# Per-batch rank-8 update: masked full-height matmuls replaced by 32-row matmuls over four PSUM banks, with rows spread by GpSimd DMAs

A Trainium2 kernel in raw Bass, reviewed for correctness before it was run.

## The reference

~~~python
import numpy as np
import jax
import jax.numpy as jnp
def _softmax(x, axis=-1):
    return jax.nn.softmax(x, axis=axis)
def _gelu(x):
    return jax.nn.gelu(x, approximate=True)
def _silu(x):
    return jax.nn.silu(x)
def _sigmoid(x):
    return jax.nn.sigmoid(x)
def _layernorm(x, axis=-1, eps=1e-05):
    m = jnp.mean(x, axis=axis, keepdims=True)
    v = jnp.var(x, axis=axis, keepdims=True)
    return (x - m) / jnp.sqrt(v + eps)
def _scatter_add(tgt, idx, src, axis=0):
    return tgt.at[idx].add(src)
def _segment_sum(src, seg, n):
    return jax.ops.segment_sum(src, seg, n)
kernel_name = 'mk_cond_resid_d2_seqx_r2_cde14d'
def setup_inputs(seed: int=0):
    np.random.seed(seed)
    _w = jnp.asarray
    def _rec_inputs():
        import jax
        import jax.numpy as jnp
        _rk = jax.random.key(seed)
        x = -0.0002928 + 1 * jax.random.normal(jax.random.fold_in(_rk, 1), (8, 1024, 512), jnp.float32)
        _lenS = 1024 - jax.random.randint(jax.random.fold_in(_rk, 7), (8,), 0, max(1, 1024 // 4) + 1, jnp.int32)
        _lenS2 = 1024 - jax.random.randint(jax.random.fold_in(_rk, 8), (8,), 0, max(1, 1024 // 4) + 1, jnp.int32)
        cond_1024 = -0.00356592 + 0.997978 * jax.random.normal(jax.random.fold_in(_rk, 11), (8, 512), jnp.float32)
        return (x, cond_1024)
    x, cond_1024 = _rec_inputs()
    def _L0_cond_setup():
        import jax, jax.numpy as jnp
        import numpy as np
        B, T, D = (128, 32, 512)
        ADA, INTER, RANK = (512, 512, 8)
        LN_EPS = 1e-05
        def _layernorm(x, g, b):
            mu = jnp.mean(x, axis=-1, keepdims=True)
            var = jnp.var(x, axis=-1, keepdims=True)
            return (x - mu) * jax.lax.rsqrt(var + LN_EPS) * g + b
        key = jax.random.key(seed)
        ks = jax.random.split(key, 9)
        return {'x': jax.random.normal(ks[0], (B, T, D), dtype=jnp.float32), 'ada_emb': jax.random.normal(ks[1], (B, ADA), dtype=jnp.float32), 'base_layer': jax.random.normal(ks[2], (D, D), dtype=jnp.float32), 'w1': jax.random.normal(ks[3], (ADA, INTER), dtype=jnp.float32) * 0.02, 'b1': jnp.zeros((INTER,), dtype=jnp.float32), 'w2': jax.random.normal(ks[4], (INTER, 2 * D * RANK), dtype=jnp.float32) * 0.02, 'b2': jnp.zeros((2 * D * RANK,), dtype=jnp.float32), 'ln_g': jnp.ones((ADA,), dtype=jnp.float32), 'ln_b': jnp.zeros((ADA,), dtype=jnp.float32)}
    _L0_cond_all = _L0_cond_setup()
    _L0_cond_in = {k: v for k, v in _L0_cond_all.items() if k in ('base_layer', 'w1', 'b1', 'w2', 'b2', 'ln_g', 'ln_b')}
    del _L0_cond_all
    def _L1_cond_setup():
        import jax, jax.numpy as jnp
        import numpy as np
        IN_FEATURES = 512
        OUT_FEATURES = 512
        BATCH = 32
        SEQ = 512
        EPS = 1e-08
        key = jax.random.key(seed)
        k1, k2, k3 = jax.random.split(key, 3)
        Efou = jax.random.normal(k1, (BATCH, SEQ, IN_FEATURES), dtype=jnp.float32)
        y = jax.random.normal(k2, (BATCH, IN_FEATURES), dtype=jnp.float32)
        weight = jax.random.normal(k3, (IN_FEATURES, OUT_FEATURES), dtype=jnp.float32)
        return {'Efou': Efou, 'y': y, 'weight': weight}
    _L1_cond_all = _L1_cond_setup()
    _L1_cond_in = {k: v for k, v in _L1_cond_all.items() if k in ('weight',)}
    del _L1_cond_all
    return {'x': x, 'cond_1024': cond_1024, 'L0_cond_base_layer': _L0_cond_in['base_layer'], 'L0_cond_w1': _L0_cond_in['w1'], 'L0_cond_b1': _L0_cond_in['b1'], 'L0_cond_w2': _L0_cond_in['w2'], 'L0_cond_b2': _L0_cond_in['b2'], 'L0_cond_ln_g': _L0_cond_in['ln_g'], 'L0_cond_ln_b': _L0_cond_in['ln_b'], 'L1_cond_weight': _L1_cond_in['weight']}
def reference(x, cond_1024, L0_cond_base_layer, L0_cond_w1, L0_cond_b1, L0_cond_w2, L0_cond_b2, L0_cond_ln_g, L0_cond_ln_b, L1_cond_weight):
    import jax
    import jax.numpy as jnp
    def _L0_cond_ref(x, ada_emb, base_layer, w1, b1, w2, b2, ln_g, ln_b):
        import jax, jax.numpy as jnp
        import numpy as np
        B, T, D = (128, 32, 512)
        ADA, INTER, RANK = (512, 512, 8)
        LN_EPS = 1e-05
        def _layernorm(x, g, b):
            mu = jnp.mean(x, axis=-1, keepdims=True)
            var = jnp.var(x, axis=-1, keepdims=True)
            return (x - mu) * jax.lax.rsqrt(var + LN_EPS) * g + b
        b, t, d = x.shape
        ae = _layernorm(ada_emb, ln_g, ln_b)
        h = jax.nn.gelu(ae @ w1 + b1, approximate=False)
        xw = h @ w2 + b2
        x_a, x_b = jnp.split(xw, 2, axis=-1)
        x_a = x_a.reshape(b, d, RANK)
        x_b = x_b.reshape(b, d, RANK)
        layer = base_layer[None, :, :] + jnp.einsum('bdr,bkr->bdk', x_a, x_b)
        out = jnp.einsum('btc,bco->bto', x, layer)
        return x + out
    def _L1_cond_ref(Efou, y, weight):
        import jax, jax.numpy as jnp
        import numpy as np
        IN_FEATURES = 512
        OUT_FEATURES = 512
        BATCH = 32
        SEQ = 512
        EPS = 1e-08
        scale = 1.0 / np.sqrt(np.float32(weight.shape[0]))
        ys = y * scale
        d = jax.lax.rsqrt(jnp.einsum('bi,io->bo', ys * ys, weight * weight) + EPS)
        out = jnp.einsum('bsi,io->bso', Efou * ys[:, None, :], weight) * d[:, None, :]
        return out
    x = x + _L0_cond_ref(x, cond_1024, L0_cond_base_layer, L0_cond_w1, L0_cond_b1, L0_cond_w2, L0_cond_b2, L0_cond_ln_g, L0_cond_ln_b)
    x = x + _L1_cond_ref(x, cond_1024, L1_cond_weight)
    return x
_drawn_inputs = setup_inputs
def setup_inputs(seed=0):
    import zlib
    import numpy as np
    out = dict(_drawn_inputs(seed))
    spreads = {'L0_cond_b1': (0.0, 0.465),
     'L0_cond_b2': (0.0, 0.1),
     'L0_cond_ln_g': (1.0, 0.6),
     'L0_cond_ln_b': (0.0, 0.8)}
    factors = {}
    for name, (base, spread) in spreads.items():
        noise = np.random.default_rng([zlib.crc32(name.encode()), seed]).standard_normal(out[name].shape)
        drawn = base * np.exp(spread * noise) if base else spread * noise
        out[name] = jnp.asarray(drawn.astype(out[name].dtype))
    for name, factor in factors.items():
        out[name] = (out[name] * factor).astype(out[name].dtype)
    return out
~~~

## The kernel before

This version passed the check below.

Parts that the change does not touch are left out, as marked.

~~~python
from contextlib import ExitStack
import concourse.bass as bass
from concourse import mybir
ALU = mybir.AluOpType
ACT = mybir.ActivationFunctionType
F32 = mybir.dt.float32
F32R = mybir.dt.float32r
P = 128
B = 8
T = 1024
D = 512
RANK = 8
KC = D // P
HALVES = 2
TH = T // HALVES
UNITS = 16
STORED = 5
BANKS = 4
RTMP = 2
LN_EPS = 1e-5
D_EPS = 1e-8
YS_SCALE = float(D) ** -0.5
STREAMS = 5
PAIRS = 8
ORDER = (1, 2, 3, 4, 0, 5, 6, 7)
W2_AFTER = {(1, 0): 3, (1, 2): 3, (2, 0): 3, (2, 2): 3, (3, 0): 2, (3, 1): 1, (3, 2): 1}
def cond_residual_kernel(nc, xT, condp, w0T, w0n, w1n, wm, w2u, b2q, out):
    ctx = ExitStack()
    with ctx:
        def sb(name, shape, dt=F32):
            return ctx.enter_context(nc.sbuf_tensor(name, shape, dt))
        def sem(name):
            return ctx.enter_context(nc.semaphore(name))
        base = sb("base", [P, STORED, KC, D])
        w0s = sb("w0s", [P, 2, KC, D], F32R)
        qs = sb("qs", [P, 2, 2, KC, D], F32R)
        rs = sb("rs", [P, KC, 2, D], F32R)
        w1s = sb("w1s", [P, KC, D])
        rtmp = sb("rtmp", [P, RTMP, D])
        stream = sb("stream", [P, 4, KC, D])
        xr = sb("xr", [P, 2, 2, TH])
        xs = sb("xs", [P, HALVES, 2, KC, TH], F32R)
        asq = sb("asq", [P, 2, D], F32R)
        csq = sb("csq", [P, 2, D], F32R)
        amk = sb("amk", [P, 2, D], F32R)
        ysb = sb("ysb", [P, KC, 64])
        dib = sb("dib", [P, KC, 64])
        ones = sb("ones", [P, P])
        ident = sb("ident", [P, P])
        sel2 = sb("sel2", [16, P])
        eye4 = sb("eye4", [P, 4, 4])
        sel3 = sb("sel3", [P, 32, 4])
        mask = sb("mask", [P, 2, 4])
        cond_prm = sb("cond_prm", [P, KC * B + 3 * KC])
        ys = sb("ys", [P, B, KC])
        dts = sb("dts", [P, B, KC])
        dinv = sb("dinv", [P, B, KC])
        lns = sb("lns", [P, 16, KC * B])
        cond = cond_prm[:, 0:KC * B].rearrange("p (k b) -> p k b", k=KC)
        prm = cond_prm[:, KC * B:].rearrange("p (i k) -> p i k", i=3)
        wms, w1sq, w0raw = base[:, 2], base[:, 3], base[:, 4]
        ysq, ae = [base[:, 1, 2, i * P:(i + 1) * P].rearrange("p (k c) -> p k c", k=KC) for i in range(2)]
        d2_rows, h_rows = base[:, 1, 2, 2 * P:3 * P], base[:, 1, 2, 3 * P:4 * P]
        b2s = base[0:16, 1, 3, :]
        hz = base[:, 3, 0, :].rearrange("p (u k r b) -> p u k r b", u=4, k=KC, r=4)
        d_spread = base[:, 3, 3, :].rearrange("p (k n) -> p k n", k=KC)
        w0nat = base[:, 4]
        asp, csp = qs[:, 1, 0, 0], qs[:, 1, 0, 1]
        perm = qs[:, 1, 0, 2].rearrange("p (o m) -> p o m", o=4)
        pairs = stream[:].rearrange("p s (q o) n -> p (s q) o n", q=2)
        streams = [stream[:, i] for i in range(4)] + [xr[:].rearrange("p c k n -> p (c k) n")]
        ab, ct, c_part = stream[:, 0, 0], stream[0:64, 0, 1], stream[0:64, 0, 2]
        tiles = [ctx.enter_context(nc.psum_tensor(f"tile{i}", [P, D], F32)) for i in range(BANKS)]
        acc2 = ctx.enter_context(nc.psum_tensor("acc2", [P, D], F32))
        spare = ctx.enter_context(nc.psum_tensor("spare", [P, D], F32))
        aux = [ctx.enter_context(nc.psum_tensor(f"aux{i}", [P, D], F32)) for i in range(2)]
        cond_loaded = sem("cond_loaded")
        w1_loaded = [sem(f"w1_loaded{i}") for i in range(KC)]
        w0_loaded = [sem(f"w0_loaded{i}") for i in range(KC)]
        w0n_loaded = sem("w0n_loaded")
        wm_loaded = sem("wm_loaded")
        b2_loaded = sem("b2_loaded")
        w2_loaded = [sem(f"w2_loaded{i}") for i in range(STREAMS)]
        x_loaded = [sem(f"x_loaded{i}") for i in range(2)]
        stored = [sem(f"stored{i}") for i in range(PAIRS)]
        consts_ready = sem("consts_ready")
        pool_step = sem("pool_step")
        mask_ready = sem("mask_ready")
        ys_ready = sem("ys_ready")
        w1sq_ready = sem("w1sq_ready")
        ysq_ready = sem("ysq_ready")
        d2_done = sem("d2_done")
        d2_copied = sem("d2_copied")
        d2_turned = sem("d2_turned")
        sum_done = sem("sum_done")
        ln_step = sem("ln_step")
        ln_root = sem("ln_root")
# ... lines 98 to 103 left out
        spread_done = sem("spread_done")
        first_fixed = sem("first_fixed")
        ae_ready = sem("ae_ready")
        h_done = sem("h_done")
# ... lines 108 to 112 left out
        acc2_steps = sem("acc2_steps")
        r_used = sem("r_used")
        r_scaled = sem("r_scaled")
        r_eyed = sem("r_eyed")
        r_hi = sem("r_hi")
        r_lo = sem("r_lo")
        tile_done = sem("tile_done")
        bank_free = sem("bank_free")
        perm_ready = sem("perm_ready")
        perm_done = sem("perm_done")
        squared = sem("squared")
        ab_ready = sem("ab_ready")
        a_hi = sem("a_hi")
        a_lo = sem("a_lo")
        amk_ready = sem("amk_ready")
        bt_done = sem("bt_done")
        cols_ready = sem("cols_ready")
        c_done = sem("c_done")
        c_halved = sem("c_halved")
        c_step = sem("c_step")
        c_hi = sem("c_hi")
        c_lo = sem("c_lo")
        ac_done = sem("ac_done")
        p_summed = sem("p_summed")
        p_hi = sem("p_hi")
        p_lo = sem("p_lo")
        x_hi = sem("x_hi")
        x_lo = sem("x_lo")
        EARLY = STORED * KC
        def main_tile(b, h, o):
            return EARLY + (b * HALVES + h) * KC + o
        def x_unit(b, h, cp):
            return (b * HALVES + h) * 2 + cp
        def keep(b, cc):
            return (b - 1) * KC + cc + 1
        def rs_free(engine, b, kc):
            if b == 0:
                return
            if b > STORED:
                engine.wait_ge(r_used, 3 * b)
            elif kc < KC - 1:
                engine.wait_ge(r_used, 3 * (b - 1) + kc + 1)
            else:
                engine.wait_ge(tile_done, b * KC)
        block = ctx.enter_context(nc.Block())
        @block.sync
        def _(sp):
            def load_w2(unit):
                at = unit % STREAMS
# ... lines 162 to 192 left out
                    if b + 1 < B:
                        for cp in range(2):
                            load_x(b + 1, h, cp)
            for i in range(PAIRS):
                sp.wait_ge(stored[i], 16 * (B * KC // PAIRS + (i == PAIRS - 1)))
        @block.gpsimd
        def _(pool):
            nc.gpsimd.memset(ones[:], 1.0).then_inc(pool_step, 1)
            nc.gpsimd.memset(base[:, 1, 2, 0:2 * P], 0.0).then_inc(pool_step, 1)
            nc.gpsimd.memset(sel3[:], 0.0).then_inc(pool_step, 1)
            nc.gpsimd.memset(eye4[:], 0.0).then_inc(pool_step, 1)
            pool.wait_ge(pool_step, 4)
            nc.gpsimd.affine_select(out=ident[:], in_=ones[:], compare_op=ALU.is_equal, fill=0.0, base=0,
                                    pattern=[[-1, P]], channel_multiplier=1).then_inc(consts_ready, 1)
            nc.gpsimd.affine_select(out=sel3[:], in_=sel3[:], compare_op=ALU.not_equal, fill=1.0, base=0,
                                    pattern=[[-4, 32], [-1, 4]], channel_multiplier=1).then_inc(consts_ready, 1)
            nc.gpsimd.affine_select(out=eye4[:], in_=eye4[:], compare_op=ALU.not_equal, fill=1.0, base=0,
                                    pattern=[[-1, 4], [1, 4]], channel_multiplier=0).then_inc(consts_ready, 1)
            nc.gpsimd.affine_select(out=sel2[:], in_=ones[0:16, :], compare_op=ALU.is_ge, fill=0.0, base=0,
                                    pattern=[[1, P]], channel_multiplier=-8).then_inc(pool_step, 1)
            pool.wait_ge(pool_step, 5)
            nc.gpsimd.affine_select(out=sel2[:], in_=sel2[:], compare_op=ALU.is_ge, fill=0.0, base=7,
                                    pattern=[[-1, P]], channel_multiplier=8).then_inc(consts_ready, 1)
            pool.wait_ge(consts_ready, 4)
            for c in range(2):
                for g in range(2):
                    for q in range(2):
                        src = ident[:, q * 64:(q + 1) * 64].rearrange("p (r b) -> p r b", b=B)[:, :, 4 * g:4 * g + 4]
                        dst = perm[:, 2 * c + g].rearrange("p (u v r b) -> p u v r b", u=2, v=2, b=4)
                        for i in range(2):
                            at = dst[:, q, i] if c else dst[:, i, q]
                            nc.gpsimd.tensor_copy(at, src).then_inc(perm_ready, 1)
            pool.wait_ge(mask_ready, 1)
            for b in range(B):
                if b < 4:
                    pool.wait_ge(squared, 1)
                else:
                    pool.wait_ge(squared, 2)
                if b == 2:
                    pool.wait_ge(tile_done, EARLY)
                elif b > 2:
                    pool.wait_ge(ac_done, keep(b - 2, KC - 1))
                nc.gpsimd.tensor_scalar(amk[:, b % 2], asq[:, b // 4].bitcast(F32), mask[:, 0, b % 4:b % 4 + 1], None,
                                        ALU.mult).then_inc(amk_ready, 1)
        @block.scalar
        def _(act):
            act.wait_ge(pool_step, 1)
            nc.scalar.activation(lns[:, 15, 0:1], ones[:, 0:1], ACT.Sqrt)
            def w0_high(kc):
                act.wait_ge(w0_eyed, kc + 1)
                nc.scalar.copy(w0s[:, 0, kc], w0raw[:, kc]).then_inc(w0_hi, 1)
            def r_high(b, kc):
                act.wait_ge(r_eyed, b * KC + kc + 1)
                rs_free(act, b, kc)
                nc.scalar.copy(rs[:, kc, 0], rtmp[:, kc % RTMP]).then_inc(r_hi, 1)
            def evacuate_base(b, chunks=range(KC)):
                for cc in chunks:
                    act.wait_ge(tile_done, b * KC + cc + 1)
                    nc.scalar.copy(base[:, b, cc, :], tiles[cc][:]).then_inc(bank_free, 1)
            def w1_square(kc):
                act.wait_ge(w1_loaded[kc], 16)
                nc.scalar.activation(w1sq[:, kc], w1s[:, kc], ACT.Square).then_inc(w1sq_ready, 1)
            w1_square(0)
            w0_high(0)
            r_high(0, 0)
            act.wait_ge(ln_step, 5)
            nc.scalar.activation(lns[:, 12, 0:B], lns[:, 2, 0:B], ACT.Sqrt).then_inc(ln_root, 1)
            w1_square(1)
# ... lines 261 to 267 left out
            r_high(0, 3)
            act.wait_ge(d2_done, 1)
            nc.scalar.copy(d2_rows, aux[1][:, 0:P]).then_inc(d2_copied, 1)
            act.wait_ge(d_step, 1)
            nc.scalar.activation(lns[:, 4], lns[:, 3], ACT.Sqrt).then_inc(d_root, 1)
            nc.scalar.activation(lns[:, 15, 0:1], ones[:, 0:1], ACT.Gelu)
            act.wait_ge(h_done, 1)
            nc.scalar.copy(h_rows, aux[1][:, P:2 * P]).then_inc(h_copied, 1)
            r_high(1, 0)
            r_high(1, 1)
            act.wait_ge(z_ready, 1)
            nc.scalar.activation(lns[:, 15], lns[:, 11], ACT.Gelu).then_inc(h_ready, 1)
            r_high(1, 2)
# ... lines 281 to 289 left out
            def x_high(b, h, cp):
                act.wait_ge(x_loaded[cp], 16 * (b * HALVES + h + 1))
                if b > 0:
                    act.wait_ge(tile_done, main_tile(b - 1, h, KC - 1) + 1)
                nc.scalar.copy(xs[:, h, 0, 2 * cp:2 * cp + 2, :], xr[:, cp]).then_inc(x_hi, 1)
            def squared_rows(to, g, bank, n):
                act.wait_ge(perm_done, n)
                nc.scalar.copy(to[:, g], bank[:]).then_inc(squared, 1)
            def q_high(b, cc):
                if b == 0:
                    act.wait_ge(tile_done, EARLY - KC + cc + 1)
                    src = tiles[cc][:]
                elif b < STORED:
                    act.wait_ge(p_summed, keep(b, cc))
                    src = base[:, b - 1, cc, :]
                else:
                    act.wait_ge(ac_done, keep(b, cc))
                    src = aux[cc % 2][:]
                if b >= 2:
                    act.wait_ge(tile_done, main_tile(b - 2, 1, KC - 1) + 1)
                nc.scalar.copy(qs[:, b % 2, 0, cc], src).then_inc(p_hi, 1)
            act.wait_ge(ab_ready, 1)
            act.wait_ge(perm_ready, 16)
            nc.scalar.copy(asp[0:64, :], ab[64:128, :]).then_inc(a_hi, 1)
            nc.scalar.copy(asp[64:128, :], ab[64:128, :]).then_inc(a_hi, 1)
            evacuate_base(3)
            r_high(4, 3)
            act.wait_ge(c_done, 1)
            nc.scalar.copy(c_part, aux[1][64:128, :]).then_inc(c_halved, 1)
            act.wait_ge(c_step, 1)
            nc.scalar.copy(csp[0:64, :], ct).then_inc(c_hi, 1)
            squared_rows(asq, 0, acc2, 1)
            squared_rows(asq, 1, aux[0], 2)
            squared_rows(csq, 0, acc2, 3)
            squared_rows(csq, 1, aux[0], 4)
            x_high(0, 0, 0)
# ... lines 326 to 328 left out
            def evacuate_out(b, h, o):
                n = main_tile(b, h, o)
                m = (b * HALVES + h) * 2 + o // 2
                act.wait_ge(tile_done, n + 1)
                if o % 2 == 0 and m >= PAIRS:
                    act.wait_ge(stored[m % PAIRS], 16 * (m // PAIRS))
                nc.scalar.activation(pairs[:, m % PAIRS, o % 2], tiles[n % BANKS][:], ACT.Copy,
                                     scale=dts[:, b, o:o + 1]).then_inc(bank_free, 1)
                alone = m == B * KC - 1
                if o % 2 == 1 or alone:
                    part = slice(o % 2, o % 2 + 1) if alone else slice(0, 2)
                    act.wait_ge(bank_free, n + 1 - KC)
                    nc.scalar.dma_start(out[b, h, o // 2, :, part],
                                        pairs[:, m % PAIRS, part]).then_inc(stored[m % PAIRS], 16)
# ... lines 343 to 368 left out
        def _(dve):
# ... lines 370 to 392 left out
            nc.vector.tensor_scalar(ys[:].rearrange("p b k -> p k b"), cond, YS_SCALE, None,
                                    ALU.mult).then_inc(ys_ready, 1)
            dve.wait_ge(ys_ready, 1)
            dve.wait_ge(pool_step, 2)
            nc.vector.tensor_tensor(ysq[:, :, 0:B], ys[:].rearrange("p b k -> p k b"),
                                    ys[:].rearrange("p b k -> p k b"), ALU.mult).then_inc(ysq_ready, 1)
            dve.wait_ge(sum_done, 1)
            step(nc.vector.tensor_scalar(row(0, B), aux[0][:, 0:B], 1.0 / D, None, ALU.mult))
            step(nc.vector.tensor_tensor(by_chunk(1), cond, over_chunks(0), ALU.subtract))
            nc.vector.tensor_tensor(row(5), row(1), row(1), ALU.mult).then_inc(ln_step, 1)
            small[0] += 1
            dve.wait_ge(ln_step, small[0])
            nc.vector.tensor_reduce(over_partitions(13), row(5).rearrange("p (k b) -> p b k", k=KC),
                                    mybir.AxisListType.X, ALU.add).then_inc(sum_done, 1)
            def add_two(kc):
                dve.wait_ge(w0_loaded[kc], 16)
                blk = w0raw[:, kc, kc * P:(kc + 1) * P]
                nc.vector.scalar_tensor_tensor(blk, ident[:], 2.0, blk, ALU.mult, ALU.add).then_inc(w0_eyed, 1)
            def w0_low(kc):
                dve.wait_ge(w0_hi, kc + 1)
                nc.vector.tensor_tensor(w0s[:, 1, kc], w0raw[:, kc], w0s[:, 0, kc].bitcast(F32),
                                        ALU.subtract).then_inc(w0_lo, 1)
            def r_scale(b, kc):
# ... lines 416 to 426 left out
                nc.vector.scalar_tensor_tensor(blk, ident[:], dinv[:, ORDER[b], kc:kc + 1], blk, ALU.mult,
                                               ALU.add).then_inc(r_eyed, 1)
            def r_low(b, kc):
                dve.wait_ge(r_hi, b * KC + kc + 1)
                nc.vector.tensor_tensor(rs[:, kc, 1], rtmp[:, kc % RTMP], rs[:, kc, 0].bitcast(F32),
                                        ALU.subtract).then_inc(r_lo, 1)
            def r_build(b):
# ... lines 434 to 440 left out
                r_low(b, 3)
            dve.wait_ge(consts_ready, 1)
            add_two(0)
            dve.wait_ge(w1_loaded[0], 16)
# ... lines 445 to 464 left out
            nc.vector.tensor_tensor(ae[:, :, 0:B], by_chunk(9), prm[:, 2].to_broadcast([P, KC, B]),
                                    ALU.add).then_inc(ae_ready, 1)
            w0_low(2)
            r_low(0, 2)
# ... lines 469 to 476 left out
            d_next(nc.vector.reciprocal(row(6), row(4)))
            d_next(nc.vector.scalar_tensor_tensor(row(7), row(6), -0.5, row(3), ALU.mult, ALU.mult))
            d_next(nc.vector.tensor_tensor(row(8), row(7), row(6), ALU.mult))
            d_next(nc.vector.scalar_tensor_tensor(dts[:].rearrange("p b k -> p k b"), by_chunk(8), 1.5, by_chunk(6),
                                                  ALU.add, ALU.mult))
            d_next(nc.vector.tensor_tensor(dinv[:].rearrange("p b k -> p k b"),
                                           dts[:].rearrange("p b k -> p k b"), by_chunk(3), ALU.mult))
            r_scale(1, 0)
            r_scale(1, 1)
            r_low(1, 0)
            r_scale(1, 2)
            r_low(1, 1)
            dve.wait_ge(h_turned, 1)
            nc.vector.tensor_tensor(by_chunk(11), turned(2), prm[:, 0].to_broadcast([P, KC, B]),
                                    ALU.add).then_inc(z_ready, 1)
            dve.wait_ge(h_ready, 1)
            dve.wait_ge(consts_ready, 4)
            for u in range(4):
                nc.vector.tensor_tensor(hz[:, u], lns[:, 15].rearrange("p (k o b) -> p k o b", k=KC, o=1)
                                        .to_broadcast([P, KC, 4, B]),
                                        eye4[:, u].rearrange("p (o r c) -> p o r c", o=1, c=1)
                                        .to_broadcast([P, KC, 4, B]), ALU.mult).then_inc(hz_ready, 1)
            r_scale(1, 3)
            r_low(1, 2)
            r_low(1, 3)
            for kc in range(KC):
                nc.vector.tensor_scalar(d_spread[:, kc], ident[:], dinv[:, ORDER[0], kc:kc + 1], None,
                                        ALU.mult).then_inc(spread_ready, 1)
            nc.vector.tensor_reduce(mask[:, 0], sel3[:].rearrange("p q b -> p b q"), mybir.AxisListType.X,
                                    ALU.add).then_inc(mask_ready, 1)
            r_build(2)
            r_build(3)
            r_scale(4, 0)
            r_scale(4, 1)
            r_low(4, 0)
            r_scale(4, 2)
            r_low(4, 1)
            r_scale(4, 3)
            def fix_first(cc):
                dve.wait_ge(w0n_loaded, 16)
                blk = w0nat[:, cc, cc * P:(cc + 1) * P]
                nc.vector.scalar_tensor_tensor(blk, ident[:], 2.0, blk, ALU.mult, ALU.add).then_inc(first_fixed, 1)
                dve.wait_ge(first_fixed, 3 * cc + 1)
                dve.wait_ge(spread_done, 1)
                nc.vector.tensor_tensor(w0nat[:, cc], spare[:], w0nat[:, cc], ALU.mult).then_inc(first_fixed, 1)
                dve.wait_ge(first_fixed, 3 * cc + 2)
                dve.wait_ge(bank_free, cc + 1)
                nc.vector.tensor_tensor(base[:, 0, cc], base[:, 0, cc], w0nat[:, cc], ALU.add).then_inc(first_fixed, 1)
            def x_low(b, h, cp):
                dve.wait_ge(x_hi, x_unit(b, h, cp) + 1)
# ... lines 527 to 534 left out
            dve.wait_ge(acc2_steps, UNITS + 1)
            nc.vector.tensor_copy(ab, acc2[:]).then_inc(ab_ready, 1)
            r_low(4, 2)
            dve.wait_ge(a_hi, 2)
# ... lines 539 to 542 left out
            columns(dib, dinv).then_inc(cols_ready, 1)
            fix_first(0)
            r_low(4, 3)
            dve.wait_ge(c_halved, 1)
            nc.vector.tensor_tensor(ct, aux[1][0:64, :], c_part, ALU.add).then_inc(c_step, 1)
            dve.wait_ge(c_hi, 1)
            nc.vector.tensor_tensor(csp[64:128, :], ct, csp[0:64, :].bitcast(F32), ALU.subtract).then_inc(c_lo, 1)
            fix_first(1)
            x_low(0, 0, 0)
            x_low(0, 0, 1)
            def p_sum(b, cc):
                if b == ORDER[0]:
                    if cc >= 2:
                        fix_first(cc)
                    dve.wait_ge(first_fixed, 3 * cc + 3)
                dve.wait_ge(ac_done, keep(b, cc))
                dve.wait_ge(bank_free, keep(b, cc))
                nc.vector.tensor_tensor(base[:, b - 1, cc, :], aux[cc % 2][:], base[:, b - 1, cc, :],
                                        ALU.add).then_inc(p_summed, 1)
            def q_low(b, cc):
                dve.wait_ge(p_hi, b * KC + cc + 1)
                src = tiles[cc][:] if b == 0 else base[:, b - 1, cc, :] if b < STORED else aux[cc % 2][:]
                nc.vector.tensor_tensor(qs[:, b % 2, 1, cc], src, qs[:, b % 2, 0, cc].bitcast(F32),
                                        ALU.subtract).then_inc(p_lo, 1)
            for cc in range(KC):
                q_low(0, cc)
            for b in range(B):
                for cp in range(2):
                    x_low(b, 1, cp)
                if b + 1 < STORED:
                    for cc in range(KC):
                        p_sum(b + 1, cc)
                elif b + 1 < B:
                    r_build(b + 1)
                    for cc in range(KC):
                        q_low(b + 1, cc)
                if b + 1 < B:
                    for cp in range(2):
                        x_low(b + 1, 0, cp)
                        if b + 1 < STORED:
                            q_low(b + 1, 2 * cp)
                            q_low(b + 1, 2 * cp + 1)
        @block.tensor
        def _(pe):
            pe.wait_ge(pool_step, 1)
            def warm_up(n):
                for _ in range(n):
                    nc.tensor.matmul(tiles[BANKS - 1][:, 0:P], ones[:], ones[:], start=True, stop=True)
            def narrow(at, small, wide, ready=None):
                for kc in range(KC):
                    if ready:
# ... lines 594 to 600 left out
            pe.wait_ge(ln_step, 1)
            nc.tensor.matmul(aux[0][:, 0:B], ones[:], lns[:, 14, 0:B], start=True, stop=True).then_inc(sum_done, 1)
            warm_up(3)
            pe.wait_ge(sum_done, 2)
            nc.tensor.matmul(aux[0][:, 64:64 + B], ones[:], lns[:, 13, 0:B], start=True,
                             stop=True).then_inc(sum_done, 1)
            warm_up(4)
            units = [0]
            def w2_unit():
# ... lines 610 to 613 left out
                for g in range(4):
                    last = nc.tensor.matmul(acc2[32 * g:32 * g + 32, :], hz[:, u // 4, u % 4], streams[u % STREAMS][:, g, :],
                                            start=False, stop=True, skip_group_check=True)
                last.then_inc(acc2_steps, 1)
            def first_base(between):
                for kc in range(KC):
                    for u, v in ((0, 0), (1, 0), (0, 1)):
# ... lines 621 to 627 left out
                        for cc in range(KC):
# ... lines 629 to 631 left out
                            if kc == KC - 1 and v:
                                last.then_inc(tile_done, 1)
                        if kc < KC - 1 and v:
                            last.then_inc(r_used, 1)
                        between(kc, u, v)
            def base_tiles(b, between):
                for kc in range(KC):
                    pe.wait_ge(r_lo, b * KC + kc + 1)
                    for cc in range(KC):
                        if kc == 0:
                            pe.wait_ge(bank_free, b * KC + cc + 1 - BANKS)
                        cols = slice(cc * P, (cc + 1) * P)
                        for u, v in ((0, 0), (0, 1), (1, 0)):
                            last = nc.tensor.matmul(tiles[cc][:], w0s[:, u, kc, cols], rs[:, kc, v],
                                                    start=kc == 0 and (u, v) == (0, 0),
                                                    stop=kc == KC - 1 and (u, v) == (1, 0))
                        if kc == KC - 1:
                            last.then_inc(tile_done, 1)
                        elif cc == KC - 1:
                            last.then_inc(r_used, 1)
                    between(b, kc)
            def aux_free(b, cc):
                n = keep(b, cc) - 1
                if n >= 2:
                    pe.wait_ge(*((p_summed, n - 1) if n - 2 < keep(STORED, 0) - 1 else (p_lo, KC + n - 1)))
            def rank_tile(b, cc, start=True):
                pe.wait_ge(amk_ready, b + 1)
                return nc.tensor.matmul((aux[cc % 2] if b else tiles[cc])[:], amk[:, b % 2, cc * P:(cc + 1) * P],
                                        csq[:, b // 4], start=start, stop=True)
            def late_base(b):
                pe.wait_ge(r_lo, b * KC + KC)
                for cc in range(KC):
                    aux_free(b, cc)
                    cols = slice(cc * P, (cc + 1) * P)
                    for kc in range(KC):
                        for u, v in ((0, 0), (0, 1), (1, 0)):
                            last = nc.tensor.matmul(aux[cc % 2][:], w0s[:, u, kc, cols], rs[:, kc, v],
                                                    start=kc == 0 and (u, v) == (0, 0), stop=False)
                    if cc == KC - 1:
                        last.then_inc(r_used, 3)
                    rank_tile(b, cc, start=False).then_inc(ac_done, 1)
            def permute(bank, which, rows):
                nc.tensor.matmul(bank[:], perm[:, which], rows, start=True, stop=True).then_inc(perm_done, 1)
            def early(kc, u, v):
                if (kc, u, v) == (1, 0, 1):
                    pe.wait_ge(ysq_ready, 1)
                    narrow(0, ysq, w1sq, ready=w1sq_ready).then_inc(d2_done, 1)
                elif (kc, u, v) == (2, 0, 0):
                    pe.wait_ge(d2_copied, 1)
                    pe.wait_ge(consts_ready, 1)
                    nc.tensor.transpose(aux[0][:, P:2 * P], d2_rows, ident[:]).then_inc(d2_turned, 1)
                elif (kc, u, v) == (2, 0, 1):
                    pe.wait_ge(wm_loaded, 16)
                    pe.wait_ge(ae_ready, 1)
                    narrow(1, ae, wms).then_inc(h_done, 1)
                elif (kc, u, v) == (3, 1, 0):
                    pe.wait_ge(h_copied, 1)
                    nc.tensor.transpose(aux[0][:, 2 * P:3 * P], h_rows, ident[:]).then_inc(h_turned, 1)
            def with_w2(b, kc):
                if (b, kc) == (1, 0):
                    pe.wait_ge(b2_loaded, 16)
                    pe.wait_ge(consts_ready, 4)
                    nc.tensor.matmul(acc2[:], sel2[:], b2s, start=True, stop=True,
                                     skip_group_check=True).then_inc(acc2_steps, 1)
                elif (b, kc) == (1, 1):
                    pe.wait_ge(spread_ready, KC)
                    for c in range(KC):
                        last = nc.tensor.matmul(spare[:, c * P:(c + 1) * P], ones[:], d_spread[:, c], start=True,
                                                stop=True)
                    last.then_inc(spread_done, 1)
                for _ in range(W2_AFTER.get((b, kc), 0)):
                    w2_unit()
                if (b, kc) == (3, 3):
                    pe.wait_ge(ab_ready, 1)
                    for c in range(KC):
                        last = nc.tensor.transpose(aux[0][:, c * 64:(c + 1) * 64], ab[0:64, c * P:(c + 1) * P],
                                                   ident[0:64, 0:64])
                    last.then_inc(bt_done, 1)
            first_base(early)
            for b in range(1, 4):
                base_tiles(b, with_w2)
            def with_chain(kc):
                if kc == 0:
# ... lines 715 to 720 left out
                    for i in range(2):
                        for g in range(2):
                            c = 2 * g + i
                            last = nc.tensor.matmul(aux[1][64 * g:64 * g + 64, c * P:(c + 1) * P], dib[:, c],
                                                    ident[:], start=False, stop=True, skip_group_check=True)
                    last.then_inc(c_done, 1)
                    pe.wait_ge(a_lo, 1)
                    permute(acc2, 0, asp)
                    permute(aux[0], 1, asp)
                elif kc == 1:
                    pe.wait_ge(c_lo, 1)
                    pe.wait_ge(squared, 2)
                    permute(acc2, 2, csp)
                    permute(aux[0], 3, csp)
            for kc in range(KC):
                pe.wait_ge(r_lo, 4 * KC + kc + 1)
                if kc == KC - 1:
                    pe.wait_ge(squared, 4)
                for cc in range(KC):
                    if kc == 0:
                        pe.wait_ge(bank_free, 3 * KC + cc + 1)
                    cols = slice(cc * P, (cc + 1) * P)
                    for u, v in ((0, 0), (0, 1), (1, 0)):
                        last = nc.tensor.matmul(tiles[cc][:], w0s[:, u, kc, cols], rs[:, kc, v],
                                                start=kc == 0 and (u, v) == (0, 0), stop=False)
                    if kc == KC - 1:
                        rank_tile(0, cc, start=False).then_inc(tile_done, 1)
                    elif cc == KC - 1:
                        last.then_inc(r_used, 1)
                with_chain(kc)
            for b in range(B):
                if b > 0:
                    pe.wait_ge(p_lo, b * KC + KC)
                for h in range(HALVES):
                    pe.wait_ge(x_lo, x_unit(b, h, 1) + 1)
                    for o in range(KC):
                        n = main_tile(b, h, o)
                        if n >= EARLY + BANKS:
                            pe.wait_ge(bank_free, n + 1 - 2 * BANKS)
                        else:
                            pe.wait_ge(p_lo, o + 1)
                        cols = slice(o * P, (o + 1) * P)
                        for cc in range(KC):
                            if n == EARLY:
                                pe.wait_ge(p_lo, cc + 1)
                            for u, v in ((0, 0), (0, 1), (1, 0)):
                                last = nc.tensor.matmul(tiles[n % BANKS][:], qs[:, b % 2, u, cc, cols],
                                                        xs[:, h, v, cc], start=cc == 0 and (u, v) == (0, 0),
                                                        stop=cc == KC - 1 and (u, v) == (1, 0))
                        last.then_inc(tile_done, 1)
                        if h == 0 and b + 1 < STORED:
                            aux_free(b + 1, o)
                            rank_tile(b + 1, o).then_inc(ac_done, 1)
                    if h == 0 and STORED <= b + 1 < B:
                        late_base(b + 1)
def kernel(**inputs):
    import numpy as np
    import concourse.bacc as bacc
    from concourse.bass_utils import run_bass_kernel_spmd
    def chunked(a):
        return np.ascontiguousarray(a.reshape(KC, P, -1).transpose(1, 0, 2))
    def columns(a):
        return np.ascontiguousarray(a.reshape(KC, P).T)
    a = {k: np.asarray(v) for k, v in inputs.items()}
    x = a["x"].reshape(B, HALVES, TH, 2, 2, P)
# ... lines 786 to 801 left out
    aps = {k: nc.dram_tensor(f"in_{k}", v.shape, F32, kind="ExternalInput").ap() for k, v in arrays.items()}
    out = nc.dram_tensor("out", (B, HALVES, 2, P, 2, TH), F32, kind="ExternalOutput").ap()
# ... lines 804 to 807 left out
~~~

## The change

The rank-8 correction of each batch used to be a 128-row matmul on a masked copy of the packed A rows. The new version permutes the rows so that each batch owns 32 adjacent partitions, and GpSimd DMAs copy those rows into all four row groups of `a4` and `c4`. The correction of each batch from 1 on then becomes four 32-row matmuls into four separate banks, `ranks`. The mask, its constants and the two-bank hand-over go away. The late batches open their accumulation groups with the rank product, and batch 0 adds its own straight from `asq` and `csq`.

~~~diff
--- before.py
+++ after.py
@@ -41,17 +41,16 @@
         xr = sb("xr", [P, 2, 2, TH])
         xs = sb("xs", [P, HALVES, 2, KC, TH], F32R)
         asq = sb("asq", [P, 2, D], F32R)
         csq = sb("csq", [P, 2, D], F32R)
-        amk = sb("amk", [P, 2, D], F32R)
+        a4 = sb("a4", [P, 2, P], F32R)
+        c4 = sb("c4", [P, 2, D], F32R)
         ysb = sb("ysb", [P, KC, 64])
         dib = sb("dib", [P, KC, 64])
         ones = sb("ones", [P, P])
         ident = sb("ident", [P, P])
         sel2 = sb("sel2", [16, P])
         eye4 = sb("eye4", [P, 4, 4])
-        sel3 = sb("sel3", [P, 32, 4])
-        mask = sb("mask", [P, 2, 4])
         cond_prm = sb("cond_prm", [P, KC * B + 3 * KC])
         ys = sb("ys", [P, B, KC])
         dts = sb("dts", [P, B, KC])
         dinv = sb("dinv", [P, B, KC])
@@ -73,8 +72,9 @@
         tiles = [ctx.enter_context(nc.psum_tensor(f"tile{i}", [P, D], F32)) for i in range(BANKS)]
         acc2 = ctx.enter_context(nc.psum_tensor("acc2", [P, D], F32))
         spare = ctx.enter_context(nc.psum_tensor("spare", [P, D], F32))
         aux = [ctx.enter_context(nc.psum_tensor(f"aux{i}", [P, D], F32)) for i in range(2)]
+        ranks = [aux[0], aux[1], acc2, spare]
         cond_loaded = sem("cond_loaded")
         w1_loaded = [sem(f"w1_loaded{i}") for i in range(KC)]
         w0_loaded = [sem(f"w0_loaded{i}") for i in range(KC)]
         w0n_loaded = sem("w0n_loaded")
@@ -84,9 +84,8 @@
         x_loaded = [sem(f"x_loaded{i}") for i in range(2)]
         stored = [sem(f"stored{i}") for i in range(PAIRS)]
         consts_ready = sem("consts_ready")
         pool_step = sem("pool_step")
-        mask_ready = sem("mask_ready")
         ys_ready = sem("ys_ready")
         w1sq_ready = sem("w1sq_ready")
         ysq_ready = sem("ysq_ready")
         d2_done = sem("d2_done")
@@ -123,9 +122,10 @@
         squared = sem("squared")
         ab_ready = sem("ab_ready")
         a_hi = sem("a_hi")
         a_lo = sem("a_lo")
-        amk_ready = sem("amk_ready")
+        spread_rows = [sem(f"spread_rows{i}") for i in range(2)]
+        rank_done = sem("rank_done")
         bt_done = sem("bt_done")
         cols_ready = sem("cols_ready")
         c_done = sem("c_done")
         c_halved = sem("c_halved")
@@ -148,9 +148,9 @@
         def rs_free(engine, b, kc):
             if b == 0:
                 return
             if b > STORED:
-                engine.wait_ge(r_used, 3 * b)
+                engine.wait_ge(ac_done, KC * (b - STORED))
             elif kc < KC - 1:
                 engine.wait_ge(r_used, 3 * (b - 1) + kc + 1)
             else:
                 engine.wait_ge(tile_done, b * KC)
@@ -198,43 +198,38 @@
         @block.gpsimd
         def _(pool):
             nc.gpsimd.memset(ones[:], 1.0).then_inc(pool_step, 1)
             nc.gpsimd.memset(base[:, 1, 2, 0:2 * P], 0.0).then_inc(pool_step, 1)
-            nc.gpsimd.memset(sel3[:], 0.0).then_inc(pool_step, 1)
             nc.gpsimd.memset(eye4[:], 0.0).then_inc(pool_step, 1)
-            pool.wait_ge(pool_step, 4)
+            pool.wait_ge(pool_step, 3)
             nc.gpsimd.affine_select(out=ident[:], in_=ones[:], compare_op=ALU.is_equal, fill=0.0, base=0,
                                     pattern=[[-1, P]], channel_multiplier=1).then_inc(consts_ready, 1)
-            nc.gpsimd.affine_select(out=sel3[:], in_=sel3[:], compare_op=ALU.not_equal, fill=1.0, base=0,
-                                    pattern=[[-4, 32], [-1, 4]], channel_multiplier=1).then_inc(consts_ready, 1)
             nc.gpsimd.affine_select(out=eye4[:], in_=eye4[:], compare_op=ALU.not_equal, fill=1.0, base=0,
                                     pattern=[[-1, 4], [1, 4]], channel_multiplier=0).then_inc(consts_ready, 1)
             nc.gpsimd.affine_select(out=sel2[:], in_=ones[0:16, :], compare_op=ALU.is_ge, fill=0.0, base=0,
                                     pattern=[[1, P]], channel_multiplier=-8).then_inc(pool_step, 1)
-            pool.wait_ge(pool_step, 5)
+            pool.wait_ge(pool_step, 4)
             nc.gpsimd.affine_select(out=sel2[:], in_=sel2[:], compare_op=ALU.is_ge, fill=0.0, base=7,
                                     pattern=[[-1, P]], channel_multiplier=8).then_inc(consts_ready, 1)
-            pool.wait_ge(consts_ready, 4)
+            pool.wait_ge(consts_ready, 3)
             for c in range(2):
                 for g in range(2):
                     for q in range(2):
                         src = ident[:, q * 64:(q + 1) * 64].rearrange("p (r b) -> p r b", b=B)[:, :, 4 * g:4 * g + 4]
-                        dst = perm[:, 2 * c + g].rearrange("p (u v r b) -> p u v r b", u=2, v=2, b=4)
+                        dst = perm[:, 2 * c + g].rearrange("p (b u v r) -> p u v r b", u=2, v=2, b=4)
                         for i in range(2):
                             at = dst[:, q, i] if c else dst[:, i, q]
                             nc.gpsimd.tensor_copy(at, src).then_inc(perm_ready, 1)
-            pool.wait_ge(mask_ready, 1)
-            for b in range(B):
-                if b < 4:
-                    pool.wait_ge(squared, 1)
-                else:
-                    pool.wait_ge(squared, 2)
-                if b == 2:
-                    pool.wait_ge(tile_done, EARLY)
-                elif b > 2:
-                    pool.wait_ge(ac_done, keep(b - 2, KC - 1))
-                nc.gpsimd.tensor_scalar(amk[:, b % 2], asq[:, b // 4].bitcast(F32), mask[:, 0, b % 4:b % 4 + 1], None,
-                                        ALU.mult).then_inc(amk_ready, 1)
+            pool.wait_ge(squared, 4)
+            for b in range(1, B):
+                if b > 2:
+                    pool.wait_ge(rank_done, b - 2)
+                rows = slice(32 * (b % 4), 32 * (b % 4) + 32)
+                for g in range(4):
+                    nc.gpsimd.dma_start(a4[32 * g:32 * g + 32, b % 2], asq[rows, b // 4, g * P:(g + 1) * P]
+                                        ).then_inc(spread_rows[b % 2], 16)
+                    nc.gpsimd.dma_start(c4[32 * g:32 * g + 32, b % 2], csq[rows, b // 4]
+                                        ).then_inc(spread_rows[b % 2], 16)
         @block.scalar
         def _(act):
             act.wait_ge(pool_step, 1)
             nc.scalar.activation(lns[:, 15, 0:1], ones[:, 0:1], ACT.Sqrt)
@@ -302,10 +297,10 @@
                 elif b < STORED:
                     act.wait_ge(p_summed, keep(b, cc))
                     src = base[:, b - 1, cc, :]
                 else:
-                    act.wait_ge(ac_done, keep(b, cc))
-                    src = aux[cc % 2][:]
+                    act.wait_ge(ac_done, (b - STORED) * KC + cc + 1)
+                    src = ranks[cc][:]
                 if b >= 2:
                     act.wait_ge(tile_done, main_tile(b - 2, 1, KC - 1) + 1)
                 nc.scalar.copy(qs[:, b % 2, 0, cc], src).then_inc(p_hi, 1)
             act.wait_ge(ab_ready, 1)
@@ -489,9 +484,9 @@
             dve.wait_ge(h_turned, 1)
             nc.vector.tensor_tensor(by_chunk(11), turned(2), prm[:, 0].to_broadcast([P, KC, B]),
                                     ALU.add).then_inc(z_ready, 1)
             dve.wait_ge(h_ready, 1)
-            dve.wait_ge(consts_ready, 4)
+            dve.wait_ge(consts_ready, 3)
             for u in range(4):
                 nc.vector.tensor_tensor(hz[:, u], lns[:, 15].rearrange("p (k o b) -> p k o b", k=KC, o=1)
                                         .to_broadcast([P, KC, 4, B]),
                                         eye4[:, u].rearrange("p (o r c) -> p o r c", o=1, c=1)
@@ -501,10 +496,8 @@
             r_low(1, 3)
             for kc in range(KC):
                 nc.vector.tensor_scalar(d_spread[:, kc], ident[:], dinv[:, ORDER[0], kc:kc + 1], None,
                                         ALU.mult).then_inc(spread_ready, 1)
-            nc.vector.tensor_reduce(mask[:, 0], sel3[:].rearrange("p q b -> p b q"), mybir.AxisListType.X,
-                                    ALU.add).then_inc(mask_ready, 1)
             r_build(2)
             r_build(3)
             r_scale(4, 0)
             r_scale(4, 1)
@@ -551,25 +544,26 @@
             x_low(0, 0, 0)
             x_low(0, 0, 1)
             def p_sum(b, cc):
                 if b == ORDER[0]:
-                    if cc >= 2:
-                        fix_first(cc)
                     dve.wait_ge(first_fixed, 3 * cc + 3)
-                dve.wait_ge(ac_done, keep(b, cc))
+                dve.wait_ge(rank_done, b)
                 dve.wait_ge(bank_free, keep(b, cc))
-                nc.vector.tensor_tensor(base[:, b - 1, cc, :], aux[cc % 2][:], base[:, b - 1, cc, :],
+                nc.vector.tensor_tensor(base[:, b - 1, cc, :], ranks[cc][:], base[:, b - 1, cc, :],
                                         ALU.add).then_inc(p_summed, 1)
             def q_low(b, cc):
                 dve.wait_ge(p_hi, b * KC + cc + 1)
-                src = tiles[cc][:] if b == 0 else base[:, b - 1, cc, :] if b < STORED else aux[cc % 2][:]
+                src = tiles[cc][:] if b == 0 else base[:, b - 1, cc, :] if b < STORED else ranks[cc][:]
                 nc.vector.tensor_tensor(qs[:, b % 2, 1, cc], src, qs[:, b % 2, 0, cc].bitcast(F32),
                                         ALU.subtract).then_inc(p_lo, 1)
             for cc in range(KC):
                 q_low(0, cc)
             for b in range(B):
                 for cp in range(2):
                     x_low(b, 1, cp)
+                if b == 0:
+                    fix_first(2)
+                    fix_first(3)
                 if b + 1 < STORED:
                     for cc in range(KC):
                         p_sum(b + 1, cc)
                 elif b + 1 < B:
@@ -649,28 +643,31 @@
                             last.then_inc(tile_done, 1)
                         elif cc == KC - 1:
                             last.then_inc(r_used, 1)
                     between(b, kc)
-            def aux_free(b, cc):
-                n = keep(b, cc) - 1
-                if n >= 2:
-                    pe.wait_ge(*((p_summed, n - 1) if n - 2 < keep(STORED, 0) - 1 else (p_lo, KC + n - 1)))
-            def rank_tile(b, cc, start=True):
-                pe.wait_ge(amk_ready, b + 1)
-                return nc.tensor.matmul((aux[cc % 2] if b else tiles[cc])[:], amk[:, b % 2, cc * P:(cc + 1) * P],
-                                        csq[:, b // 4], start=start, stop=True)
+            def rank_tiles(b, stop=True):
+                pe.wait_ge(spread_rows[b % 2], 128 * ((b + 1) // 2))
+                if b == 1:
+                    pe.wait_ge(squared, 4)
+                    pe.wait_ge(first_fixed, 3 * KC)
+                elif b <= STORED:
+                    pe.wait_ge(p_summed, keep(b - 1, KC - 1))
+                else:
+                    pe.wait_ge(p_lo, KC * b)
+                for cc in range(KC):
+                    rows = slice(32 * cc, 32 * cc + 32)
+                    last = nc.tensor.matmul(ranks[cc][:], a4[rows, b % 2], c4[rows, b % 2], start=True, stop=stop)
+                last.then_inc(rank_done, 1)
             def late_base(b):
+                rank_tiles(b, stop=False)
                 pe.wait_ge(r_lo, b * KC + KC)
                 for cc in range(KC):
-                    aux_free(b, cc)
                     cols = slice(cc * P, (cc + 1) * P)
                     for kc in range(KC):
                         for u, v in ((0, 0), (0, 1), (1, 0)):
-                            last = nc.tensor.matmul(aux[cc % 2][:], w0s[:, u, kc, cols], rs[:, kc, v],
-                                                    start=kc == 0 and (u, v) == (0, 0), stop=False)
-                    if cc == KC - 1:
-                        last.then_inc(r_used, 3)
-                    rank_tile(b, cc, start=False).then_inc(ac_done, 1)
+                            last = nc.tensor.matmul(ranks[cc][:], w0s[:, u, kc, cols], rs[:, kc, v],
+                                                    start=False, stop=kc == KC - 1 and (u, v) == (1, 0))
+                    last.then_inc(ac_done, 1)
             def permute(bank, which, rows):
                 nc.tensor.matmul(bank[:], perm[:, which], rows, start=True, stop=True).then_inc(perm_done, 1)
             def early(kc, u, v):
                 if (kc, u, v) == (1, 0, 1):
@@ -689,9 +686,9 @@
                     nc.tensor.transpose(aux[0][:, 2 * P:3 * P], h_rows, ident[:]).then_inc(h_turned, 1)
             def with_w2(b, kc):
                 if (b, kc) == (1, 0):
                     pe.wait_ge(b2_loaded, 16)
-                    pe.wait_ge(consts_ready, 4)
+                    pe.wait_ge(consts_ready, 3)
                     nc.tensor.matmul(acc2[:], sel2[:], b2s, start=True, stop=True,
                                      skip_group_check=True).then_inc(acc2_steps, 1)
                 elif (b, kc) == (1, 1):
                     pe.wait_ge(spread_ready, KC)
@@ -735,17 +732,21 @@
             for kc in range(KC):
                 pe.wait_ge(r_lo, 4 * KC + kc + 1)
                 if kc == KC - 1:
                     pe.wait_ge(squared, 4)
+                    for cc in range(KC):
+                        nc.tensor.matmul(tiles[cc][:], asq[0:32, 0, cc * P:(cc + 1) * P], csq[0:32, 0], start=False,
+                                         stop=False)
                 for cc in range(KC):
                     if kc == 0:
                         pe.wait_ge(bank_free, 3 * KC + cc + 1)
                     cols = slice(cc * P, (cc + 1) * P)
                     for u, v in ((0, 0), (0, 1), (1, 0)):
                         last = nc.tensor.matmul(tiles[cc][:], w0s[:, u, kc, cols], rs[:, kc, v],
-                                                start=kc == 0 and (u, v) == (0, 0), stop=False)
+                                                start=kc == 0 and (u, v) == (0, 0),
+                                                stop=kc == KC - 1 and (u, v) == (1, 0))
                     if kc == KC - 1:
-                        rank_tile(0, cc, start=False).then_inc(tile_done, 1)
+                        last.then_inc(tile_done, 1)
                     elif cc == KC - 1:
                         last.then_inc(r_used, 1)
                 with_chain(kc)
             for b in range(B):
@@ -767,11 +768,10 @@
                                 last = nc.tensor.matmul(tiles[n % BANKS][:], qs[:, b % 2, u, cc, cols],
                                                         xs[:, h, v, cc], start=cc == 0 and (u, v) == (0, 0),
                                                         stop=cc == KC - 1 and (u, v) == (1, 0))
                         last.then_inc(tile_done, 1)
-                        if h == 0 and b + 1 < STORED:
-                            aux_free(b + 1, o)
-                            rank_tile(b + 1, o).then_inc(ac_done, 1)
+                        if (h, o) == ((0, 3) if b == 0 else (0, 0)) and b + 1 < STORED:
+                            rank_tiles(b + 1)
                     if h == 0 and STORED <= b + 1 < B:
                         late_base(b + 1)
 def kernel(**inputs):
     import numpy as np
~~~

## The check

The check is the build for the chip, then a run in the instruction-level simulator with its race detector on. The run must end, and the outputs must be finite and agree with the reference within bounds. The ways it can end:

A. it passes
B. a data race: two accesses to the same memory (SBUF, PSUM or DRAM) that nothing orders, a PSUM bank conflict among them
C. a semaphore race: a wait that different increments can meet, or an increment or clear that is not ordered with a wait and can change what the wait sees
D. deadlock or hang: instructions wait on each other for ever, whether the build finds the cycle, the simulator stops, or the run times out
E. NaN or inf turns up in an output or on the way
F. wrong values: finite, but they differ from the reference by more than the check allows
G. a read of memory that was never written or still holds another tile's data, or an access out of bounds
H. the build refuses the kernel: no space, an operand or instruction that the hardware rules do not allow, or a check of the builder such as low-precision accumulation
I. the chip stops the program with an error

## The review, before the run

**Row layout.** `perm` is now viewed as `"p (b u v r) -> p u v r b"`, which is 4·2·2·8 = 128 columns. Batch b therefore holds rows 32·(b%4) to +32 of group b//4. A still uses `dst[:, i, q]` and C uses `dst[:, q, i]`, so all four hi/lo products appear. `perm_ready` still totals 16. Row group g of `a4` receives columns `g * P:(g + 1) * P` of A, and group cc feeds `ranks[cc]`, so the output rows match the old `amk` slice. Batch 0 reads `asq[0:32, 0]`, which is right.

**Spread DMAs.** Each batch issues 8 DMAs of 16, which is 128. PE waits for `128 * ((b + 1) // 2)`:
- Odd batches 1, 3, 5, 7 need 128, 256, 384, 512.
- Even batches 2, 4, 6 need 128, 256, 384.

Reuse of a parity is held by `pool.wait_ge(rank_done, b - 2)`. That increment follows the matmuls that had already waited for the whole previous total. Two batches' increments therefore never mix on one semaphore, and `a4`/`c4` are not overwritten while being read. The sources are complete at `squared` 4 and are never rewritten.

**The four banks before batch 1.**
- `aux[0]` and `acc2`: their last readers are ScalarE's `squared_rows`, covered by `pe.wait_ge(squared, 4)`.
- `aux[1]`: DVE's sum into `ct` precedes `c_lo`, which PE already awaited.
- `spare`: read by `fix_first`, covered by `first_fixed` 12.

**Bank reuse.** Batches 2 to 5 wait for `keep(b - 1, KC - 1)`, which is 4, 8, 12, 16 sums. Batches 6 and 7 wait for `p_lo` 24 and 28, which also implies ScalarE's `q_high` reads. ScalarE and DVE read a `ranks` bank only after `ac_done` or `rank_done`.

**Deadlock.** PE stops after tile (0,0,3) for `first_fixed` 12. DVE gets there after `x_low(0, 1, 1)`. The old kernel already needed that step before (0,0,3), because `aux_free` at o = 2 waited for `p_summed` 1. The first four main tiles have no `bank_free` wait, so PE needs no output evacuation first. Later rank tiles are issued earlier than before, on conditions PE has already met.

**`rs` reuse.** Batch 5 uses `r_used` up to 15 (3 + 9 + 3) and `tile_done` 20. Batches 6 and 7 wait for `ac_done` 4 and 8, after every late matmul of the previous batch.

**Constants.** `pool_step` now reaches 3, then 4, and `consts_ready` ends at 3. All visible waits for 4 were lowered. `ident` is still the first increment. A stale wait in the omitted lines would hang, but none is visible.

**PSUM accumulation.** In `late_base` each rank matmul has `start=True` over all 128 partitions of its own bank, and the full matmuls add with `start=False`. For batch 0 the rank matmuls enter groups opened at kc = 0, and `stop` moves to the last full matmul. Different row groups write different banks, as the PSUM page of the Trainium skill requires of concurrent row tiles.

**Space.** The tensors sum to 212,080 bytes per partition, against about 208 KiB by the Trainium skill's SBUF page. That is 480 bytes more than before, with about 750 left.

**Operand rules.** The copies go float32r to float32r. The Trainium skill's DMA page counts this as a cast and allows it only from GpSimd, which is the issuer here. The values are already rounded, so nothing is lost. Row starts 0/32/64/96 are legal for these 32-row slices, and the earlier code already relied on an output at partition 96 without an explicit position.

**Least trust:** what the builder says of float32r in a 32-row tile at partition 96, the float32r DMA, and the thin SBUF margin. No ordering fault remains in the code shown.

A 73%, B 5%, C 3%, D 4%, E 1%, F 4%, G 1%, H 8%, I 1%.

Forecast: A.

## The result

The version passed the check. It also gave the right result on a Trainium2 chip.

## Why

The version passed the simulator check with its race detector, and it gave the right result on a chip. No run with a part left out is shown, so each "would have" below is traced from the code and was not run.

**The row layout.** `perm` is now read as `"p (b u v r) -> p u v r b"`, so a batch's 32 product rows lie side by side. Both sides of the product use the same view, and all four (i, q) pairs are kept. The old masked matmul added 96 zero rows to the same 32 terms. Changing the order for only one of A and C would have paired wrong rows and given finite, wrong numbers.

**The spare bank and `fix_first`.** `ranks` contains `spare`, which `fix_first` reads through `spare[:]`. PE writes it in `rank_tiles(1)` only after `pe.wait_ge(first_fixed, 3 * KC)`, that is 12. DVE therefore has to finish all four `fix_first` calls before `p_sum(1, 0)`, which waits for `rank_done` 1.

The change moves `fix_first(2)` and `fix_first(3)` ahead of the `p_sum` loop. Left at their old place inside `p_sum` at `cc >= 2`, they would stand behind that wait. PE would wait for 12 with only 6 increments made, and DVE would wait for PE. Dropping PE's `first_fixed` wait with the calls left there would have made `fix_first(2)` and `fix_first(3)` read `spare` after PE had written batch 1's rank product into it. Dropping it with the calls moved would have left PE's write of `spare` unordered with DVE's read.

**Reuse of the four banks.** Batches 2 to 5 wait for `p_summed` at 4, 8, 12 and 16, which is every sum of the batch before. Batches 6 and 7 wait for `p_lo` at 24 and 28. `q_low` waits for `p_hi`, so this covers ScalarE's read too. For batch 6 `p_summed` says nothing of these reads: that count stops at 16, and batch 5's banks are read by `q_high` and `q_low`.

**The row buffers.** Each batch adds 8 × 16 = 128 to `spread_rows[b % 2]`, and PE waits for the whole total, `128 * ((b + 1) // 2)`. The next batch of the same parity starts only after `pool.wait_ge(rank_done, b - 2)`. `rank_done` is raised by the last of the four matmuls. Without the Pool wait, a later batch could overwrite rows being read, and its increments could help an earlier wait to pass.

**Accumulation.** In `late_base` the rank matmul now opens each bank with `start=True`. Every base matmul has `start=False`, so the base adds to the rank product. Keeping the old `start=kc == 0 and (u, v) == (0, 0)` there would have thrown the rank product away. In the batch 0 path the opposite holds: the group opens at `kc == 0`, so the added rank matmul correctly has `start=False`.

**Reuse of `rs`.** `late_base` no longer raises `r_used`, so `rs_free` for `b > STORED` waits for `ac_done` at `KC * (b - STORED)`, which is 4 and 8. `r_used` stops at 15. The old wait for `3 * b`, 18 for batch 6, would never have been met.

**Renumbered constants.** The removed memset was the third, so `pool_step` 1 and 2 keep their meaning. Removing `sel3` leaves three `consts_ready` increments, and the visible waits for 4 became 3. One missed wait would have hung.

The evidence does not show whether the change saves time. It also does not show which of these waits could be dropped without the check noticing. The omitted lines are supported only by the pass and the chip result.

## On a chip

A simulator pass alone leaves open how the chip treats 32-row matmuls at partitions 0, 32, 64 and 96 that may overlap in time, and float32r-to-float32r copies issued from GpSimd. The reported chip result was right, so both worked in that run, though it says nothing about speed. This rests on the code and on that reported result.

## The review in hindsight

The forecast was right. The deciding steps were the count that "PE stops after tile (0,0,3) for `first_fixed` 12", set against DVE's order, and the bank-by-bank list of last readers before batch 1. Those close the two likeliest failures, a cycle between PE and DVE and a race on `spare`.

One sentence is too broad: "Later rank tiles are issued earlier than before, on conditions PE has already met." That holds for `p_summed` and `p_lo`, since PE has already waited for `p_lo` of the current batch. It does not hold for `spread_rows`, which PE first waits for inside `rank_tiles`. The missing step is short: the DMAs for batch b wait only for `squared` 4 and, from batch 3 on, for `rank_done` b − 2. PE has passed both points by then, so no cycle can form.

The review also checked that `ac_done` replaces `r_used` for batches 6 and 7. It did not say that the old threshold would have become unreachable. The places named as least trustworthy, the float32r forms and the SBUF margin, caused no trouble.

## What to carry to other kernels

When scratch banks are pooled, list the last reader of each bank before its first new write, and check that the reader stands ahead of any wait on the new writer. Here that meant moving two `fix_first` calls. When a producer stops raising a semaphore or a constant is removed, recount every wait on that semaphore to its final total. When two batches share a DMA semaphore, wait for the full total and hold the next batch until the earlier rows have been consumed.
